# A change to a kernel

A Trainium2 kernel in raw Bass. Each change is traced through the code before it is run; then its result is given, and at the end why.

## The inputs

The reference program's inputs, by name, type and shape:

~~~text
L0_attn_x: float32 [1, 2048, 128]
L0_attn_Wq: float32 [16, 128, 64]
L0_attn_Wk: float32 [16, 128, 64]
L0_attn_Wv: float32 [16, 128, 64]
L0_attn_Wp: float32 [1024, 128]
L0_attn_bp: float32 [128]
L0_attn_rel_table: float32 [33, 16]
L0_ffn_w_gate: float32 [352, 128]
L0_ffn_w_up: float32 [352, 128]
L0_ffn_w_down: float32 [128, 352]
~~~

## The kernel

This version passes the check below. Parts that the changes do not touch are left out, as marked.

~~~python
from contextlib import ExitStack
import concourse.bass as bass
from concourse import mybir
F32 = mybir.dt.float32
F16 = mybir.dt.float16
BF16 = mybir.dt.bfloat16
I32 = mybir.dt.int32
ALU = mybir.AluOpType
ACT = mybir.ActivationFunctionType
AX = mybir.AxisListType
P = 128
T = 2048
C = 128
H = 16
D = 64
I = 352
BLOCK = 16
MAX_REL = 16
NT = T // P
NC4 = T // 512
NCH = T // 256
BAND = P + MAX_REL
VW = 2 * D + 2
BIG = 2.0 ** 100
MASK = -(2.0 ** 64)
LINE = 2 * P + MAX_REL
EPS = 1e-5
ROUND = 1.5 * 2.0 ** 22
GROUPS = []
# ... lines 30 to 33 left out
NG = len(GROUPS)
LAST_GROUP = [max(g for g in range(NG) if GROUPS[g][0] == c) for c in range(NCH)]
def group_columns(g):
    _, tiles = GROUPS[g]
    return tiles[-1][1] + tiles[-1][2]
# ... lines 39 to 49 left out
BANDED = [g for g in range(NG) if band_regions(g)]
def banded_through(g):
    return sum(1 for x in BANDED if x <= g)
def max_items(tiles):
    items = [([(i, 512 * n, 512, 0)], [4 * i + n]) for i in tiles for n in range((i + 1) // 4)]
    items += [([(i, 512 * ((i + 1) // 4), 384, 0)], [4 * i + (i + 1) // 4]) for i in tiles if i % 4 == 2]
    for keys in (256, 128):
        pair = [i for i in tiles if (i + 1) % 4 == keys // P]
        items.append(([(i, 512 * ((i + 1) // 4), keys, keys * n) for n, i in enumerate(pair)],
                      [4 * i + (i + 1) // 4 for i in pair]))
    return items
NM0 = len(max_items(range(NT // 2)))
MAX_ITEMS = max_items(range(NT // 2)) + max_items(range(NT // 2, NT))
NM = len(MAX_ITEMS)
FIRST_PARTS = ((0, 8), (8, 12), (12, 16))
FIRST_ITEMS, FIRST_ENDS = [], []
# ... lines 66 to 68 left out
NM_FIRST = len(FIRST_ITEMS)
assert NM % 2 == 0 and NM_FIRST % 2 == 0
def items_of(h):
    return MAX_ITEMS if h else FIRST_ITEMS
def part_ends(h):
    return (NM0, NM) if h else FIRST_ENDS
def tile_part(h, part):
    a, b = FIRST_PARTS[part] if h == 0 else (NT // 2 * part, NT // 2 * part + NT // 2)
    return slice(a, b)
def items_before(h, n):
    return NM_FIRST + NM * (h - 1) + n if h else n
def parts_before(h, part):
    return len(FIRST_PARTS) + 2 * (h - 1) + part if h else part
HI_LAG, LO_LAG, LAG = 1, 2, 4
NR = 4
MAX_AT = 2
SPLIT_SLOT = 6
QUANT_AT = {(1, 9): 0, (1, 12): 1, (1, 13): 2, (1, 16): 3, (1, 17): 4, (3, 9): 5, (3, 12): 6, (3, 13): 7, (3, 16): 8, (3, 17): 9,
            (7, 9): 10, (7, 16): 11, (9, 9): 12, (9, 16): 13, (11, 9): 14, (11, 16): 15, (13, 9): 16, (13, 12): 17, (13, 16): 18,
            (14, 9): 19}
ODD_USES = {1: ("proj", 1, 3), 2: ("mt", 0, 1), 7: ("tr", 0, 0), 9: ("proj", 2, 0), 11: ("mt", 1, 0), 12: ("tr", 0, 1),
            15: ("proj", 2, 1), 17: ("tr", 0, 2), 19: ("proj", 2, 2)}
EVEN_USES = {1: ("proj", 1, 3), 2: ("mt", 0, 1), 5: ("tr", -1, 3), 7: ("v", 2, 0), 9: ("proj", 2, 0), 10: ("mt", 1, 0),
             12: ("v", 2, 1), 14: ("v", 2, 2), 15: ("proj", 2, 1), 17: ("v", 2, 3), 19: ("proj", 2, 2)}
LAST_EVEN = {1: ("proj", 1, 3), 2: ("mt", 0, 1), 5: ("tr", -1, 3), 10: ("mt", 1, 0), 12: ("wt", 0, 0), 14: ("wt", 0, 1),
             17: ("wt", 0, 2)}
FIRST_HEAD = {0: ("proj", 1, 0), 1: ("proj", 1, 1), 2: ("proj", 1, 2), 3: ("mt", 0, 1), 4: ("proj", 1, 3), 7: ("v", 2, 0),
              9: ("mt", 0, 2), 11: ("proj", 2, 0), 12: ("v", 2, 1), 13: ("mt", 1, 0), 14: ("v", 2, 2), 15: ("proj", 2, 1),
              17: ("v", 2, 3), 19: ("proj", 2, 2)}
FIRST_ATTEND = (3, 4, 6, 8, 9, 11, 13, 15)
ITEM_COUNTS = [2, 1, 2, 1, 1, 2, 2, 2, 2, 3, 2, 2, 1, 2, 2, 2, 1, 2, 2, 2]
ITEMS_AT = [list(range(sum(ITEM_COUNTS[:k]), sum(ITEM_COUNTS[:k + 1]))) for k in range(NG)]
assert sum(ITEM_COUNTS) == NM
FIRST_COUNTS = [4, 4, 4, 0, 3, 3, 3, 4, 3] + [3] * 10 + [2]
assert sum(FIRST_COUNTS[:3]) == FIRST_ENDS[1] - FIRST_ENDS[0] and sum(FIRST_COUNTS[:9]) == NM_FIRST - FIRST_ENDS[0]
assert sum(FIRST_COUNTS[9:]) == sum(ITEM_COUNTS[:NG - MAX_AT])
def slot_items(u, heads):
    h, s = divmod(u, NG)
    if h == 0:
        a = sum(FIRST_COUNTS[:s]) + FIRST_ENDS[0]
        return [(0, n) if n < NM_FIRST else (1, n - NM_FIRST) for n in range(a, a + FIRST_COUNTS[s])]
    head = h if s < MAX_AT else h + 1
    return [(head, n) for n in ITEMS_AT[(s - MAX_AT) % NG]] if head < heads else []
LAST_FIRST_USE = ("mt", 0, 0)
def bank_use(u, heads=10 ** 9):
    h, s = divmod(u, NG)
    uses = FIRST_HEAD if h == 0 else LAST_EVEN if h == H - 2 else ODD_USES if h % 2 else EVEN_USES
    kind, dh, c = uses.get(s, (None, 0, 0))
    hh = h + dh
    if kind is None or hh < 0 or hh >= heads:
        return None
    return kind, hh, c
def use_before(u, heads):
    u -= 1
    while u >= 0 and not bank_use(u, heads):
        u -= 1
    return bank_use(u, heads) if u >= 0 else LAST_FIRST_USE
def layer_kernel(nc, x, wq, wk, wv, wp, bp, rel_table, w_gate, w_up, w_down, out):
    max_dram = nc.dram_tensor("max_scratch", (2, T), F16, kind="Internal").ap()
    band_dram = nc.dram_tensor("band_scratch", (2, H, LINE), F32, kind="Internal").ap()
    with ExitStack() as ctx:
        def sb(name, shape, dt=F32):
            return ctx.enter_context(nc.sbuf_tensor(name, shape, dt))
        def pb(name, cols):
            return ctx.enter_context(nc.psum_tensor(name, [P, cols], F32))
        def sem(name):
            return ctx.enter_context(nc.semaphore(name))
# ... lines 136 to 140 left out
        xt = sb("x_channels", [P, T])
# ... lines 142 to 149 left out
        x16 = sb("x_parts", [P, 2, T], F16)
# ... lines 151 to 162 left out
        on = sb("out_pair", [P, NT, P])
        mxp = sb("max_parts", [P, NT, 4])
# ... lines 165 to 179 left out
        wv16 = sb("wv_parts", [P, 2, H * D], F16)
# ... lines 181 to 183 left out
        wp_sb = sb("wp", [P, H // 2, C])
        bp_sb = sb("bp", [P, C])
# ... lines 186 to 203 left out
        s_x, s_w = units[:, 0:1], units[:, 4:5]
# ... lines 205 to 216 left out
        wq_all, wv_sb = pf[:, H * BAND:H * BAND + H * D], hf[:, 0:H * D]
        wk_all = vs[1][:].bitcast(F32)[:, 0:H * D]
        keys_in_sb = hf[:, H * D:H * D + H * BAND]
        band_rows = hf[:, 3400:3400 + 2 * LINE].rearrange("p (s j) -> p s j", s=2)
        v_bank = [st[1][:, 0:512], st[1][:, 512:1024], ov[:, 0:512], st[0][:, 512:1024]]
        top_bank = [st[0][:, 512:1024], st[1][:, 512:1024], st[0][:, 0:512]]
        TOPS = [(4, 5), (5, 8), (8, 9)]
        first_bank = [mx[:, 0:512], mx[:, 512:1024], ov[:, 0:512], misc[:, 0:512]]
        def ot(pair):
            v = vo[:].rearrange("p (q two) n -> p q (two n)", two=2)
            return v[:, bass.ds(pair, 1), 0:T].rearrange("p q n -> p (q n)")
        x_in = [sem(f"x_in{c}") for c in range(NC4)]
        w_in, wv_in, t_in, small_in = [sem("wq_in"), sem("wk_in")], sem("wv_in"), sem("t_in"), sem("small_in")
        table_in, consts = sem("table_in"), sem("consts")
        xt_ready, xt_done = sem("xt_ready"), sem("xt_done")
        stat_ready, top_ps, top_rd, bc_ps, scales_ready = (sem(n) for n in ("stat_ready", "top_ps", "top_rd", "bc_ps", "scales_ready"))
        band_ps, band_row, band_out, band_in = sem("band_ps"), sem("band_row"), sem("band_out"), sem("band_in")
        bmax_ready, xbp_ready = sem("bmax_ready"), sem("xbp_ready")
        keys_in, bkey_ready, band_done = sem("keys_in"), sem("bkey_ready"), sem("band_done")
        v_ready, v_hi, v_lo = sem("v_ready"), sem("v_hi"), sem("v_lo")
        units_ready, f_ready, all_scales = sem("units_ready"), sem("f_ready"), sem("all_scales")
        wv_high, wv_low, wv_units_ready, x_unit_ready = (sem(n) for n in ("wv_high", "wv_low", "wv_units_ready", "x_unit_ready"))
        wquant, wt_ready, wt_done = sem("wquant"), sem("wt_ready"), sem("wt_done")
        dve = sem("dve_chain")
        w_mul, w_high, w_low = sem("w_mul"), sem("w_high"), sem("w_low")
        w_place = sem("w_place")
        w_units_ready, x_high, x_low = sem("w_units_ready"), sem("x_high"), sem("x_low")
        w_loaded = [sem("w_loaded0"), sem("w_loaded1")]
        v_loaded = [sem("v_loaded0"), sem("v_loaded1")]
        proj_ready, qk_hi, qk_lo = sem("proj_ready"), sem("qk_hi_done"), sem("qk_lo_done")
        shuf = [sem(f"shuffled{c}") for c in range(2)]
        mx_filled, mx_reduced, m16_ready = sem("mx_filled"), sem("mx_reduced"), sem("m16_ready")
        mxt_ready = sem("mxt_ready")
# ... lines 250 to 262 left out
        def at(i, h, per, k):
            return i * (2 * per) + (h * per + k)
        def held(eng, value):
            if not isinstance(value, int):
                eng.compute_val(value)
            return value
        def load_w(sp, i, h):
            p = h % 2
            for n, w in enumerate((wq, wk)):
                src = w[bass.ds(i * 2 + h, 1), :, :].rearrange("o c d -> (o c) d")
                sp.dma_start(wqk[p][:, D * n:D * n + D], src).then_inc(w_loaded[p], 16)
        def shuffle_high(sp, h, half):
            p, cols = h % 2, slice(1024 * half, 1024 * half + 1024)
            both = ops[0:D, 2 + p:8:4, cols]
            sp.dma_start(both, t_hi[D:P, cols].rearrange("p (o n) -> p o n", o=1).to_broadcast([D, 2, 1024]))\
                .then_inc(shuf[half], 16)
            sp.dma_start(ma[p][0:D, cols], t_hi[0:D, cols]).then_inc(shuf[half], 16)
            sp.dma_start(ma[p][D:P, cols], t_hi[0:D, cols]).then_inc(shuf[half], 16)
        def shuffle_low(sp, h, half):
            p, cols = h % 2, slice(1024 * half, 1024 * half + 1024)
            sp.dma_start(sa[p][D:P, cols], t_lo[D:P, cols]).then_inc(shuf[half], 16)
            sp.dma_start(mb[p][0:D, cols], t_lo[0:D, cols]).then_inc(shuf[half], 16)
        def shuffle(sp, i, h, half):
            sp.wait_ge(qk_lo, at(i, h, NC4, 2 * half + 2))
            if h >= 2:
                sp.wait_ge(st_ready, at(i, h - 1, NG, 0))
            shuffle_high(sp, h, half)
            shuffle_low(sp, h, half)
        def write_max(sp, h, part):
            tiles = tile_part(h, part)
            n = tiles.stop - tiles.start
            sp.wait_ge(mt_done, parts_before(h, part) + 1)
            row = max_dram[h % 2, P * tiles.start:P * tiles.stop].rearrange("(t p) -> t p", p=P)
            sp.dma_start(row, m_rows[0:n, part, :]).then_inc(max_out[part], 16)
        def spread_max(sp, h, part):
            tiles = tile_part(h, part)
            cols = slice(P * tiles.start, P * tiles.stop)
            sp.wait_ge(max_out[part], 16 if part == 2 else 16 * (h + 1))
            if h:
                sp.wait_ge(st_ready, at(0, h - 1, NG, 1))
            row = max_dram[h % 2:h % 2 + 1, cols]
            sp.dma_start(mb[h % 2][D:P, cols], row.to_broadcast([D, cols.stop - cols.start])).then_inc(mb_done[part], 16)
        def load_v(sp, i, h):
            p = h % 2
            sp.wait_ge(v_lo, NC4 * (i + h // 2 + 1))
            if h >= 2:
                sp.wait_ge(pv_done, at(i, h - 1, NG, 0))
            pair = v16[:, NT * (h - p):NT * (h - p) + 2 * NT, :].rearrange("p (t two) w -> p t two w", two=2)
            sp.dma_start(vs[p][:].rearrange("p (t w) -> p t w", w=VW), pair[:, :, p, :]).then_inc(v_loaded[p], 16)
        def fetch(sp, i, h, more=True):
# ... lines 313 to 333 left out
        def misc_free(pe, i, event):
# ... lines 335 to 343 left out
            else:
                pe.wait_ge(tr_done, i * NC4 + ((h - 1) // 2 * NC4 + c + 1))
        def project(pe, i, h, c):
            p = h % 2
            cols = slice(512 * c, 512 * c + 512)
            if h == 0:
                pe.wait_ge(w_loaded[0], 32)
                pe.matmul(first_bank[c], wqk[0][:], xt[:, cols], start=True, stop=True).then_inc(proj_ready, 1)
                return
            pe.wait_ge(w_low, at(i, h, 1, 0))
            for n, (a, b) in enumerate(((0, 0), (0, 1), (1, 0))):
                last = pe.matmul(misc[:, 0:512], w16[:, p, a, :], x16[:, b, cols], start=(n == 0), stop=(n == 2))
            last.then_inc(proj_ready, 1)
        def project_v(pe, i, h, c, bank=None):
            bank = misc[:, 0:512] if bank is None else bank
            q = i + h // 2
            for n in range(4):
                t = slice((4 * c + n) * P, (4 * c + n) * P + P)
                for k, (a, b) in enumerate(((0, 0), (0, 1), (1, 0))):
                    last = pe.matmul(bank[:, P * n:P * n + P], x16[:, a, t], wv16[:, b, P * q:P * q + P],
                                     start=(k == 0), stop=(k == 2))
            last.then_inc(v_ready, 1)
        def max_fill(pe, i, h, n):
            p = h % 2
            segs, _ = items_of(h)[n]
            pe.wait_ge(shuf[0 if n < NM0 else 1], 80 * (h + 1))
            if h or n >= 2:
                pe.wait_ge(mx_reduced, items_before(h, n) - 1)
            bank = mx[:, 512 * (n % 2):512 * (n % 2) + 512]
            for t, key, keys, col in segs:
                end = (t + 1) * P
                own = key <= t * P < key + keys
                beside = not own and key <= t * P - MAX_REL < key + keys
                last = pe.matmul(bank[:, col:col + keys], ma[p][:, t * P:t * P + P], sa[p][:, key:key + keys],
                                 start=True, stop=not (own or beside))
                if own:
                    a = max(key, t * P - MAX_REL) if t else 0
                    b0 = a - (t * P - MAX_REL)
                    last = pe.matmul(bank[:, col + a - key:col + end - key], idb[:],
                                     bias_max[:, bass.ds(i * 2 + h, 1), b0:BAND].rearrange("p o n -> p (o n)"),
                                     start=False, stop=True)
                if beside:
                    a = t * P - MAX_REL
                    last = pe.matmul(bank[:, col + a - key:col + keys], idb[:],
                                     bias_max[:, bass.ds(i * 2 + h, 1), 0:MAX_REL].rearrange("p o n -> p (o n)"),
                                     start=False, stop=True)
            last.then_inc(mx_filled, 1)
        def turn_max(pe, i, h, part):
            tiles = tile_part(h, part)
            pe.wait_ge(m16_ready, parts_before(h, part) + 1)
            pe.matmul(misc[0:tiles.stop - tiles.start, 0:P], m16[:, tiles], id16[:], start=True, stop=True).then_inc(mt_ready, 1)
# ... lines 395 to 437 left out
        def turn_out(pe, i, h, c):
            pe.wait_ge(norm_done, at(i, h, NCH, 2 * c + 2))
            for n in range(4):
                last = pe.transpose(misc[:, P * n:P * n + P], on[:, 4 * c + n, :], id32[:])
            last.then_inc(tr_ready, 1)
        def qk_high(act, i, h, c):
            act.wait_ge(proj_ready, at(i, h, NC4, c + 1))
            if h:
                act.wait_ge(shuf[c // 2], i * 160 + 80 * h)
            act.activation(t_hi[:, 512 * c:512 * c + 512], misc[:, 0:512] if h else first_bank[c], ACT.Copy,
                           scale=s_p if h else s_q).then_inc(qk_hi, 1)
        V_SCALE = 2.0 ** -15 / C
        def v_high(act, i, h, c, bank=None):
            bank = misc[:, 0:512] if bank is None else bank
            q = i + h // 2
            act.wait_ge(v_ready, NC4 * q + c + 1)
            n = 2 * (NT * q + 4 * c)
            act.activation(v16[:, n:n + 8, 0:D], bank.rearrange("p (n d) -> p n d", d=D), ACT.Copy, scale=V_SCALE).then_inc(v_hi, 1)
        def v_low(v, i, h, c, bank=None):
            bank = misc[:, 0:512] if bank is None else bank
            q = i + h // 2
            v.wait_ge(v_hi, NC4 * q + c + 1)
            n = 2 * (NT * q + 4 * c)
            v.scalar_tensor_tensor(v16[:, n:n + 8, D + 1:2 * D + 1], bank.rearrange("p (n d) -> p n d", d=D), V_SCALE,
                                   v16[:, n:n + 8, 0:D], ALU.mult, ALU.subtract).then_inc(v_lo, 1)
        def keep_max(v, i, h, part):
            tiles = tile_part(h, part)
            n = tiles.stop - tiles.start
            v.wait_ge(mt_ready, parts_before(h, part) + 1)
            if h:
                v.wait_ge(max_out[part], 16 * h)
            v.tensor_copy(m_rows[0:n, part, :], misc[0:n, 0:P]).then_inc(mt_done, 1)
        def keep_out(v, i, h, c):
            v.wait_ge(tr_ready, i * NC4 + ((h - 1) // 2 * NC4 + c + 1))
            v.tensor_copy(ot(i + (h - 1) // 2)[:, 512 * c:512 * c + 512], misc[:, 0:512]).then_inc(tr_done, 1)
# ... lines 473 to 484 left out
        def exps(act, i, h, g):
            if g in BANDED:
                act.wait_ge(band_done, at(i, h, len(BANDED), banded_through(g)))
            else:
                act.wait_ge(st_ready, at(i, h, NG, g + 1))
            if h or g >= NR:
                act.wait_ge(lo_done, at(i, h, NG, g - NR + 1))
            n = group_columns(g)
            act.activation(pr[:, g % NR, 0:n], st[g % 2][:, 0:n], ACT.Exp, scale=exp_scale).then_inc(exp_done, 1)
        def prob_high(act, i, h, g):
            act.wait_ge(exp_done, at(i, h, NG, g + 1))
            if h or g >= 4:
                act.wait_ge(pv_done, at(i, h, NG, g - 3))
            n = group_columns(g)
            act.activation(ph[g % 4][:, 0:n], pr[:, g % NR, 0:n], ACT.Copy).then_inc(hi_done, 1)
        def split_w(pool, i, h):
            p = h % 2
            w16_free = held(pool, at(i, h - 2, NC4, NC4)) if h >= 2 else 0
            mul = held(pool, at(i, h, 1, 0))
            last = held(pool, at(i, h - 1, 1, 0)) if h >= 2 else 0
            pool.wait_ge(w_loaded[p], i * 32 + (h // 2 + 1) * 32)
            if h >= 2:
                pool.wait_ge(w_low, last)
                pool.wait_ge(proj_ready, w16_free)
            pool.tensor_tensor(w_scaled[:], wqk[p][:], w_units[:], ALU.mult).then_inc(w_mul, 1)
            pool.tensor_tensor(w16[:, p, 0, :], wqk[p][:], w_units[:], ALU.mult).then_inc(w_high, 1)
            pool.wait_ge(w_mul, mul)
            pool.wait_ge(w_high, mul)
            pool.tensor_tensor(w16[:, p, 1, :], w_scaled[:], w16[:, p, 0, :], ALU.subtract).then_inc(w_low, 1)
        def prob_low(pool, i, h, g):
            pool.wait_ge(hi_done, at(i, h, NG, g + 1))
            n = group_columns(g)
            pool.tensor_tensor(pl[g % 4][:, 0:n], pr[:, g % NR, 0:n], ph[g % 4][:, 0:n], ALU.subtract).then_inc(lo_done, 1)
        def qk_low(v, i, h, c):
            v.wait_ge(qk_hi, at(i, h, NC4, c + 1))
            cols = slice(512 * c, 512 * c + 512)
            v.scalar_tensor_tensor(t_lo[:, cols], misc[:, 0:512] if h else first_bank[c], s_p if h else s_q, t_hi[:, cols], ALU.mult, ALU.subtract)\
                .then_inc(qk_lo, 1)
        def max_reduce(v, i, h, n):
            segs, outs = items_of(h)[n]
            v.wait_ge(mx_filled, items_before(h, n) + 1)
            keys, a = segs[0][2], 512 * (n % 2)
            flat = mxp[:].rearrange("p t n -> p (t n)")
            if len(segs) == 1:
                dst, src = flat[:, outs[0]:outs[0] + 1], mx[:, a:a + keys]
            else:
                dst = flat[:, outs[0]:outs[1] + 1:outs[1] - outs[0]]
                src = mx[:, a:a + 2 * keys].rearrange("p (s k) -> p s k", k=keys)
            v.tensor_reduce(dst, src, AX.X, ALU.max).then_inc(mx_reduced, 1)
        def max_combine(v, i, h, part):
            rows = tile_part(h, part)
            v.wait_ge(mx_reduced, items_before(h, part_ends(h)[part]))
            v.tensor_reduce(mxt[:, rows], mxp[:, rows, :], AX.X, ALU.max).then_inc(mxt_ready, 1)
            v.wait_ge(mxt_ready, parts_before(h, part) + 1)
            if h:
                v.wait_ge(mt_ready, parts_before(h - 1, 2 if h == 1 and part else part) + 1)
            v.tensor_scalar(m16[:, rows], mxt[:, rows], 2.0 ** -21, None, ALU.mult, ALU.max, accum_out=mx_top[:]).then_inc(m16_ready, 1)
        def normalise(v, i, h, c):
            v.wait_ge(pv_done, at(i, h, NG, LAST_GROUP[c] + 1))
# ... lines 544 to 553 left out
        def lagged(u, lag):
            return divmod(u - lag, NG)
# ... lines 556 to 601 left out
        def quantise(v, n):
            half, step = divmod(n, 5)
            part, step = half % 2, 5 * (half // 2) + step
            a, b = ((0, 6 * C), (6 * C, 6 * C + I))[part]
            if n == 0:
                v.wait_ge(t_in, 16 * 7)
            else:
                v.wait_ge(wquant, n)
            fp4_step(v, wraw[:, a:b], wraw[:, a:b], wraw[:, a:b], wb, a, b, step).then_inc(wquant, 1)
# ... lines 611 to 619 left out
        def keep_weights(act, i, h, n):
            act.wait_ge(wt_ready, n + 1)
            if n < 2:
                act.activation(wgu[:, I * n:I * n + I], misc[:, 0:I], ACT.Copy).then_inc(wt_done, 1)
            else:
                act.activation(wd[:, 0:2, :].rearrange("p k c -> p (k c)"), misc[:, 0:2 * C], ACT.Copy)
                act.activation(wd[0:rest, 2, :], misc[0:rest, 2 * C:3 * C], ACT.Copy).then_inc(wt_done, 1)
        rest = I - 2 * P
        def attend_bank(c):
            return bank_b if c == 1 else bank_a
        def attend(pe, c, first, end):
            bank = attend_bank(c)
            if first == 0:
                if c < 2:
                    pe.wait_ge(mx_reduced, items_before(H, 0))
                else:
                    pe.wait_ge(xn_rd, c - 1 if c == 2 else c)
            for k in range(first, end):
                pe.wait_ge(tr_done, NC4 * k + c + 1)
                for t in range(4):
                    a = 512 * c + P * t
                    pe.matmul(bank[:, P * t:P * t + P], ot(k)[:, a:a + P], wp_sb[:, k, :], start=(k == t == 0), stop=False,
                              skip_group_check=True)
            if end == H // 2:
                if c == 0:
                    pe.wait_ge(xbp_ready, 1)
                for t in range(4):
                    last = pe.matmul(bank[:, P * t:P * t + P], id32[:], xb[:, 4 * c + t, :], start=False, stop=True,
                                     skip_group_check=True)
                last.then_inc(att_ready, 1)
        def bank_b_free(pe, x_kept, hid_kept):
            if x_kept:
                pe.wait_ge(xqt_rd, x_kept)
            if hid_kept:
                pe.wait_ge(hqt_rd, hid_kept)
# ... lines 655 to 665 left out
        def keep_x(act, c):
            act.wait_ge(xqt_ps, c + 1)
            if c > 1:
                act.wait_ge(gu_ps, 4 * (c - 1))
            act.activation(xqt[c % 2], bank_b if c else misc[:, 0:512], ACT.Copy).then_inc(xqt_rd, 1)
        def gate_up(pe, c, t):
            b = st[t % 2]
# ... lines 673 to 683 left out
        def silu(act, c, t):
            act.wait_ge(gu_ps, 4 * c + t + 1)
            if c:
                act.wait_ge(ha_rd, 2 * c - 1 + t // 2)
            act.activation(hid[:, I * t:I * t + I], st[t % 2][:, 0:I], ACT.Silu).then_inc(silu_rd, 1)
        n_links = [0]
        def link(v, ins):
            n_links[0] += 1
            ins.then_inc(dve, 1)
            v.wait_ge(dve, n_links[0])
        def stats(v, c, bank, ready, s):
            v.wait_ge(ready, c + 1)
            for n in range(4):
                last = v.bn_stats(bn[:, s + n, :], bank[:, P * n:P * n + P])
            link(v, last)
            for n in range(4):
                last = v.bn_aggr(mv[:, s + n, :], bn[:, s + n, :])
            last.then_inc(var_rd, 1)
        def stats_x(v, c):
            stats(v, c, attend_bank(c), att_ready, 0)
        def stats_z(v, c):
            stats(v, c, ov, z_ps, 4)
        def root(act, b, s):
            act.wait_ge(var_rd, b + 1)
            if b == 0:
                act.wait_ge(consts, EPS_SET)
            act.activation(ve[:, s:s + 4], mv[:, s:s + 4, 1], ACT.Sqrt, bias=floor[:, 1:2]).then_inc(std_rd, 1)
        def centre(v, b, s):
            v.wait_ge(std_rd, b + 1)
            link(v, v.reciprocal(rstd[:, s:s + 4], ve[:, s:s + 4]))
            v.scalar_tensor_tensor(shift[:, s:s + 4], mv[:, s:s + 4, 0], -1.0, rstd[:, s:s + 4], ALU.mult, ALU.mult).then_inc(shift_rd, 1)
        def norm_x(act, b, c):
            act.wait_ge(shift_rd, b + 1)
            for t in range(4):
                last = act.activation(xb[:, 4 * c + t, :], attend_bank(c)[:, P * t:P * t + P], ACT.Identity, bias=shift[:, t:t + 1],
                                      scale=rstd[:, t:t + 1])
            last.then_inc(xn_rd, 1)
        def norm_z(act, b, c):
            act.wait_ge(shift_rd, b + 1)
            if c > 1:
                act.wait_ge(out_sems[c - 2], 16)
            for t in range(4):
                last = act.activation(y_out[c % 2][:, P * t:P * t + P], ov[:, P * t:P * t + P], ACT.Identity,
                                      bias=shift[:, 4 + t:5 + t], scale=rstd[:, 4 + t:5 + t])
            last.then_inc(zn_rd, 1)
        def magic_add(v, a, b):
            return v.scalar_tensor_tensor(a, b, ROUND, a, ALU.add, ALU.add)
        def magic_sub(v, a, b):
            return v.scalar_tensor_tensor(a, a, ROUND, b, ALU.subtract, ALU.subtract)
        def scale_x(v, c):
            x1 = xb[:, 4 * c:4 * c + 4, :].rearrange("p t c -> p (t c)")
            v.wait_ge(xn_rd, c + 1)
            link(v, fp4_scale_step(v, x1, xmax[:], None, None, 4 * C, 0))
            v.sem_inc(xmax_rd, 1)
            link(v, fp4_inverse(v, xmax[:], xinv))
            link(v, v.reciprocal(xinv, xinv))
            fp4_divide(v, x1, xa, xinv, 4 * C).then_inc(xa_rd, 1)
        def clamp_x(act, c):
            act.wait_ge(xa_rd, c + 1)
            if c == 0:
                act.wait_ge(consts, FLOOR_SET)
            act.activation(xbb, xa, ACT.Abs, scale=2.0 ** 22).then_inc(x_abs, 1)
            act.wait_ge(x_abs, c + 1)
            act.activation(xbb, xbb, ACT.Relu, bias=floor[:, 0:1]).then_inc(x_clamp, 1)
        def round_x(v, c):
            v.wait_ge(x_clamp, c + 1)
            link(v, magic_add(v, xa, xbb))
            link(v, magic_sub(v, xa, xbb))
            if c:
                v.wait_ge(xqt_ps, c)
            v.wait_ge(xscale_rd, c + 1)
            fp4_multiply(v, xa, xq, xscale[:], 4 * C).then_inc(xq_rd, 1)
        def gated(v, c, t):
            v.wait_ge(silu_rd, 4 * c + t + 1)
            h = hid[:, I * t:I * t + I]
            v.tensor_tensor(h, h, st[t % 2][:, 512:512 + I], ALU.mult).then_inc(hid_rd, 1)
        def hid_scales(v, c, k):
            v.wait_ge(hid_rd, 4 * c + 2 * k + 2)
            if c:
                v.wait_ge(hq_rd, 2 * c - 1 + k)
            link(v, fp4_scale_step(v, tile_pair(hid, k), half_scale(amax, k), None, None, NH, 0))
            link(v, fp4_inverse(v, half_scale(amax, k), half_scale(qinv, k)))
            v.reciprocal(half_scale(qinv, k), half_scale(qinv, k)).then_inc(hscale_rd, 1)
        def factor_x(pool, c):
            pool.wait_ge(xmax_rd, c + 1)
            if c:
                pool.wait_ge(xq_rd, c)
            pool.tensor_scalar(xscale[:], xmax[:], 1.0 / 6.0, 1e-12, ALU.mult, ALU.max).then_inc(xscale_rd, 1)
        def divide_hid(pool, c, k):
            pool.wait_ge(hscale_rd, 2 * c + k + 1)
            fp4_divide(pool, tile_pair(hid, k), tile_pair(qa, k), half_scale(qinv, k), NH).then_inc(ha_rd, 1)
            pool.tensor_scalar(half_scale(qscale, k), half_scale(amax, k), 1.0 / 6.0, 1e-12, ALU.mult, ALU.max)\
                .then_inc(hfactor_rd, 1)
        def scale_hid(eng, c, k, done):
            eng.wait_ge(hr_rd, 2 * c + k + 1)
            eng.wait_ge(hfactor_rd, 2 * c + k + 1)
            if c:
                eng.wait_ge(hqt_ps, 4 * (c - 1) + 2 * k + 2)
            fp4_multiply(eng, tile_pair(qa, k), tile_pair(hq, k), half_scale(qscale, k), NH).then_inc(done, 1)
        def clamp_hid(act, c, k):
            act.wait_ge(ha_rd, 2 * c + k + 1)
            act.activation(tile_pair(qb, k), tile_pair(qa, k), ACT.Abs, scale=2.0 ** 22).then_inc(h_abs, 1)
            act.wait_ge(h_abs, 2 * c + k + 1)
            act.activation(tile_pair(qb, k), tile_pair(qb, k), ACT.Relu, bias=floor[:, 0:1]).then_inc(h_clamp, 1)
        def round_hid(v, c, k):
            v.wait_ge(h_clamp, 2 * c + k + 1)
            link(v, magic_add(v, tile_pair(qa, k), tile_pair(qb, k)))
            magic_sub(v, tile_pair(qa, k), tile_pair(qb, k)).then_inc(hr_rd, 1)
# ... lines 792 to 808 left out
        def keep_hid(act, c, t):
            bank = bank_b if t % 2 else misc
            act.wait_ge(hqt_ps, 4 * c + t + 1)
            if c:
                act.wait_ge(z_ps, c)
            act.activation(hqt[:, t, :], bank[:, 0:3 * P], ACT.Copy).then_inc(hqt_rd, 1)
        def project_down(pe, c, t):
            if t == 0 and c:
# ... lines 817 to 841 left out
        def steps(engine, eng):
            for u in range(H * NG):
                slot(engine, eng, 0, u, begin=0, end=H * NG)
                beside_heads(engine, eng, u)
# ... lines 846 to 855 left out
        def blocks(t, n):
            return t[:, 0:n].rearrange("p (b e) -> p b e", e=BLOCK)
        def wide(t, n):
            return t.rearrange("p (b o) -> p b o", o=1).to_broadcast([P, n // BLOCK, BLOCK])
        def fp4_scale_step(v, src, most, scale, inverse, n, step):
            if step == 0:
                return v.tensor_reduce(most, blocks(src, n), AX.X, ALU.max, apply_absolute_value=True)
            if step == 1:
                return v.tensor_scalar(scale, most, 1.0 / 6.0, 1e-12, ALU.mult, ALU.max)
            if step == 2:
                return v.reciprocal(most, scale)
            return v.tensor_scalar(inverse, most, 1.0 - 2.0 ** -22, None, ALU.mult)
        def fp4_inverse(v, most, divisor):
            return v.tensor_scalar(divisor, most, (1.0 + 2.0 ** -22) / 6.0, 1e-12 * (1.0 + 2.0 ** -22), ALU.mult, ALU.max)
        def fp4_divide(eng, src, a, inverse, n):
            return eng.tensor_tensor(blocks(a, n), blocks(src, n), wide(inverse, n), ALU.mult)
        def fp4_round_step(v, a, b, n, step):
            a, b = a[:, 0:n], b[:, 0:n]
            if step == 0:
                return v.tensor_scalar(b.bitcast(I32), a.bitcast(I32), 0x7F800000, None, ALU.bitwise_and)
            if step == 1:
                return v.tensor_scalar(b, b, 1.0, 1.5 * 2.0 ** 22, ALU.max, ALU.mult)
            return v.tensor_tensor(a, a, b, ALU.add if step == 2 else ALU.subtract)
        def fp4_multiply(eng, a, dst, scale, n):
            return eng.tensor_tensor(blocks(dst, n), blocks(a, n), wide(scale, n), ALU.mult)
        NH = 2 * I
        def tile_pair(t, k):
            return t[:, NH * k:NH * k + NH]
        def half_scale(t, k):
            return t[:, NH // BLOCK * k:NH // BLOCK * (k + 1)]
        STATS = [NC4 + 2, NC4 + 4, NC4 + 5]
        def find_top(pe, r):
            a, b = TOPS[r]
            if r == 0:
                pe.wait_ge(consts, PICK_SET)
            if r == 2:
                pe.wait_ge(xt_done, NC4)
            pe.wait_ge(stat_ready, STATS[r])
            pe.matmul(top_bank[r][0:b - a, 0:P], stat[:, a:b], id32[:], start=True, stop=True).then_inc(top_ps, 1)
        def spread_tops(pe, r):
            n = TOPS[r][1] - TOPS[r][0]
            pe.wait_ge(top_rd, r + 1)
            pe.matmul(top_bank[r][:, 0:n], ones[0:n, :], top_diag[0:n, 0:n] if n > 1 else top_row[0:1, :],
                      start=True, stop=True).then_inc(bc_ps, 1)
        def largest(v, r):
            n = TOPS[r][1] - TOPS[r][0]
            v.wait_ge(top_ps, r + 1)
            if n > 1:
                link(v, v.tensor_reduce(top_row[0:n], top_bank[r][0:n, 0:P], AX.X, ALU.max))
                v.tensor_scalar(top_diag[0:n, 0:n], id32[0:n, 0:n], top_row[0:n], None, ALU.mult).then_inc(top_rd, 1)
            else:
                v.tensor_reduce(top_row[0:1], top_bank[r][0:1, 0:P], AX.X, ALU.max).then_inc(top_rd, 1)
        def spread_top(r):
            return top_bank[r][:, 0:TOPS[r][1] - TOPS[r][0]]
        STAT_SET, PICK_SET, IDS_SET, ROWS_SET, MAX_SET, V_SET, FLOOR_SET, EPS_SET = 2, 7, 12, 10, 13, 17, 18, 19
# ... lines 911 to 913 left out
        def _(sp):
            for c in range(NC4):
                tokens = x[0, 512 * c:512 * c + 512].rearrange("(t p) c -> p t c", p=P)
                sp.dma_start(xb[:, 4 * c:4 * c + 4, :], tokens).then_inc(x_in[c], 16)
            load_w(sp, 0, 0)
            for n, (dst, w) in enumerate(((wq_all, wq), (wk_all, wk))):
                sp.dma_start(dst, w.rearrange("h c d -> (h c d)").rearrange("(p n) -> p n", p=P)).then_inc(w_in[n], 16)
            sp.wait_ge(band_row, 2)
            sp.dma_start(band_dram.rearrange("s h j -> h s j"), band_rows[0:H]).then_inc(band_out, 16)
            sp.dma_start(wv_sb.rearrange("c (h d) -> c h d", h=H), wv.rearrange("h c d -> c h d")).then_inc(wv_in, 16)
            load_w(sp, 0, 1)
            sp.wait_ge(band_out, 16)
            for s, dst, done in ((1, bands_in.rearrange("p (h c) -> p h c", h=H), band_in), (0, keys_in_sb.rearrange("p (h c) -> p h c", h=H), keys_in)):
                line = bass.AP(tensor=band_dram.tensor, offset=s * H * LINE, ap=[[1, P], [LINE, H], [1, BAND]])
                sp.dma_start(dst, line).then_inc(done, 16)
            for half in range(2):
                sp.wait_ge(qk_hi, 2 * half + 2)
                shuffle_high(sp, 0, half)
                sp.wait_ge(qk_lo, 2 * half + 2)
                shuffle_low(sp, 0, half)
            write_max(sp, 0, 0)
            spread_max(sp, 0, 0)
            load_v(sp, 0, 0)
            fetch(sp, 0, 1)
            sp.wait_ge(w_place, 1)
# ... lines 939 to 954 left out
        def _(pool):
# ... lines 956 to 976 left out
            pool.memset(mxp[:], -BIG).then_inc(consts, 1)
            for p in range(2):
                pool.wait_ge(consts, MAX_SET + p)
                pool.memset(sc[p][D:P, :], -(2.0 ** 15)).then_inc(consts, 1)
            pool.wait_ge(consts, MAX_SET + 2)
            pool.memset(v16[:, :, D:D + 1], 1.0).then_inc(consts, 1)
            pool.memset(v16[:, :, VW - 1:VW], 0.0).then_inc(consts, 1)
            pool.memset(floor[:, 0:1], -ROUND).then_inc(consts, 1)
            pool.memset(floor[:, 1:2], EPS).then_inc(consts, 1)
            pool.wait_ge(w_units_ready, 1)
            split_w(pool, 0, 1)
            pool.wait_ge(xt_ready, NC4)
            pool.wait_ge(small_in, 32)
            pool.tensor_tensor(xb[:], xb[:], bp_sb[:].rearrange("p (o c) -> p o c", o=1).to_broadcast([P, NT, C]),
                               ALU.add).then_inc(xbp_ready, 1)
            pool.wait_ge(proj_ready, NC4)
            pool.wait_ge(x_low, 1)
            pool.memset(wraw, 0.0).then_inc(w_place, 1)
            steps("pool", pool)
# ... lines 996 to 1013 left out
            divide_hid(pool, 3, 0)
            divide_hid(pool, 3, 1)
            scale_hid(pool, 3, 0, hq_rd)
        @block.scalar
        def _(act):
            act.dma_start(table[0:2 * MAX_REL + 1, :], rel_table).then_inc(table_in, 16)
            for c in range(NC4):
                act.wait_ge(xt_ready, c + 1)
                act.activation(xt[:, 512 * c:512 * c + 512], st[c % 2][:, 0:512], ACT.Copy).then_inc(xt_done, 1)
            act.dma_start(bp_sb[:], bp.rearrange("(o c) -> o c", o=1).to_broadcast([P, C])).then_inc(small_in, 16)
            act.dma_start(wp_sb[:], wp.rearrange("(q p) c -> p q c", p=P)).then_inc(small_in, 16)
            act.wait_ge(x_unit_ready, 1)
            act.wait_ge(xt_done, NC4)
            act.activation(x16[:, 0, :], xt[:], ACT.Copy, scale=s_x).then_inc(x_high, 1)
            act.wait_ge(scales_ready, 1)
            for c in range(NC4):
                qk_high(act, 0, 0, c)
            act.wait_ge(wv_units_ready, 1)
            act.activation(wv16[:, 0, :], wv_sb, ACT.Copy, scale=s_w).then_inc(wv_high, 1)
            act.wait_ge(f_ready, 1)
            act.wait_ge(band_in, 16)
            turned = bands_in.rearrange("p (h c) -> p h c", h=H)[:, :, ::-1]
            act.activation(bias_max[:], turned, ACT.Copy, scale=f_scale).then_inc(bmax_ready, 1)
            act.wait_ge(keys_in, 16)
            turned = keys_in_sb.rearrange("p (h c) -> p h c", h=H)[:, :, ::-1]
            act.activation(bias_keys[:], turned, ACT.Copy, scale=f_scale).then_inc(bkey_ready, 1)
            for c in range(NC4):
                if c == 0:
                    act.wait_ge(consts, V_SET)
                v_high(act, 0, 0, c, v_bank[c])
            act.wait_ge(all_scales, 1)
            act.reg_load(exp_scale, k8[0:1, 1:2].bitcast(I32))
            steps("act", act)
            root(act, 0, 0)
            norm_x(act, 0, 0)
            clamp_x(act, 0)
# ... lines 1050 to 1112 left out
        def _(pe):
# ... lines 1114 to 1117 left out
            for c in range(NC4):
                pe.wait_ge(x_in[c], 16)
                if c >= 2:
                    pe.wait_ge(xt_done, c - 1)
                for n in range(4):
                    last = pe.transpose(st[c % 2][:, P * n:P * n + P], xb[:, 4 * c + n, :], id32[:])
                last.then_inc(xt_ready, 1)
            pe.wait_ge(band_row, 2)
            find_top(pe, 0)
            pe.wait_ge(xt_done, 1)
            project(pe, 0, 0, 0)
            spread_tops(pe, 0)
            for c in range(1, NC4):
                pe.wait_ge(xt_done, c + 1)
                project(pe, 0, 0, c)
            find_top(pe, 1)
            spread_tops(pe, 1)
            find_top(pe, 2)
            spread_tops(pe, 2)
            pe.wait_ge(consts, IDS_SET)
            pe.wait_ge(bmax_ready, 1)
            pe.wait_ge(qk_lo, NC4)
            for n in range(FIRST_ENDS[0]):
                max_fill(pe, 0, 0, n)
            turn_max(pe, 0, 0, 0)
            pe.wait_ge(x_low, 1)
            pe.wait_ge(wv_low, 1)
            for c in range(NC4):
                project_v(pe, 0, 0, c, v_bank[c])
            steps("pe", pe)
            attend(pe, 1, 0, 3)
            attend(pe, 1, 3, 6)
            attend(pe, 1, 6, 8)
            attend(pe, 2, 0, 3)
            attend(pe, 2, 3, 6)
            turn_x(pe, 0)
            weigh(pe, 0, H - 1, NG - 4)
            weigh(pe, 0, H - 1, NG - 3)
# ... lines 1156 to 1215 left out
        def _(v):
# ... lines 1217 to 1245 left out
            link(v, v.tensor_scalar(floor, tops[:, 3:4], 2.0 / C, 1.0 / C, ALU.mult, ALU.max))
            link(v, v.scalar_tensor_tensor(bound, tops[:, 1:3], top_x, floor.to_broadcast([P, 2]), ALU.mult, ALU.max))
            link(v, v.reciprocal(inv, bound))
            link(v, v.tensor_scalar(s_q[0:D], inv[0:D, 0:1], 2.0 ** 15 / C, None, ALU.mult))
            link(v, v.tensor_scalar(s_q[D:P], inv[D:P, 1:2], 2.0 ** 15 / C, None, ALU.mult))
            v.sem_inc(scales_ready, 1)
            link(v, v.scalar_tensor_tensor(f_scale, inv[:, 0:1], D ** 0.5 * (2.0 ** 15 / C) ** 2, inv[:, 1:2],
                                        ALU.mult, ALU.mult))
            v.sem_inc(f_ready, 1)
            qk_low(v, 0, 0, 0)
            qk_low(v, 0, 0, 1)
            v.wait_ge(wv_in, 16)
            v.tensor_reduce(stat[:, 8:9], wv_sb, AX.X, ALU.max, apply_absolute_value=True).then_inc(stat_ready, 1)
            largest(v, 2)
            qk_low(v, 0, 0, 2)
            qk_low(v, 0, 0, 3)
            v.wait_ge(bc_ps, 3)
            link(v, v.tensor_scalar(top_v, spread_top(2), 1e-30, None, ALU.max))
            link(v, v.reciprocal(units[:, 4:5], top_v))
            link(v, v.tensor_scalar(units[:, 4:5], units[:, 4:5], 2.0 ** 15, None, ALU.mult))
            v.sem_inc(wv_units_ready, 1)
            v.wait_ge(x_high, 1)
            v.scalar_tensor_tensor(x16[:, 1, :], xt[:], s_x, x16[:, 0, :], ALU.mult, ALU.subtract).then_inc(x_low, 1)
            link(v, v.reciprocal(units[:, 1:4], tops[:, 1:4]))
            link(v, v.tensor_scalar(units[:, 1:4], units[:, 1:4], 2.0 ** 15, None, ALU.mult))
            for n in range(2):
                link(v, v.tensor_scalar(w_units[:, D * n:D * n + D], pick[:, 0:1].to_broadcast([P, D]), 0.0, units[:, n + 1:n + 2],
                                     ALU.mult, ALU.add))
                link(v, v.scalar_tensor_tensor(s_p[D * n:D * n + D], tops[D * n:D * n + D, n + 1:n + 2], 2.0 ** -30,
                                            tops[D * n:D * n + D, 0:1], ALU.mult, ALU.mult))
            link(v, v.tensor_tensor(s_p, s_p, s_q, ALU.mult))
            v.sem_inc(w_units_ready, 1)
            v.wait_ge(wv_high, 1)
            v.scalar_tensor_tensor(wv16[:, 1, :], wv_sb, s_w, wv16[:, 0, :], ALU.mult, ALU.subtract).then_inc(wv_low, 1)
            link(v, v.scalar_tensor_tensor(e_scale, bound[:, 0:1], D ** -0.5 * (C / 2.0 ** 15) ** 2, bound[:, 1:2],
                                        ALU.mult, ALU.mult))
            link(v, v.scalar_tensor_tensor(un_v, top_x, C / 2.0 ** 15, top_v, ALU.mult, ALU.mult))
            v.sem_inc(all_scales, 1)
            v.wait_ge(consts, V_SET)
            for n in range(FIRST_ENDS[0]):
                max_reduce(v, 0, 0, n)
            max_combine(v, 0, 0, 0)
            keep_max(v, 0, 0, 0)
            for c in range(NC4):
                v_low(v, 0, 0, c, v_bank[c])
            v.wait_ge(bkey_ready, 1)
            steps("dve", v)
            centre(v, 0, 0)
            scale_x(v, 0)
            stats_x(v, 1)
            centre(v, 1, 0)
            round_x(v, 0)
            scale_x(v, 1)
            round_x(v, 1)
# ... lines 1300 to 1350 left out
_INS = ['L0_attn_x', 'L0_attn_Wq', 'L0_attn_Wk', 'L0_attn_Wv', 'L0_attn_Wp', 'L0_attn_bp', 'L0_attn_rel_table',
        'L0_ffn_w_gate', 'L0_ffn_w_up', 'L0_ffn_w_down']
_OUTS = [((1, T, C), 'float32')]
def kernel(**inputs):
# ... lines 1355 to 1360 left out
    for name in _INS:
        a = _np.ascontiguousarray(inputs[name])
        arrays[f"in_{name}_dram"] = a
        args.append(nc.dram_tensor(f"in_{name}_dram", a.shape, _mybir.dt.from_np(a.dtype), kind="ExternalInput").ap())
    for i, (shape, dtype) in enumerate(_OUTS):
        dt = _mybir.dt.from_np(_np.dtype(dtype))
        args.append(nc.dram_tensor(f"out_{i}_dram", shape, dt, kind="ExternalOutput").ap())
# ... lines 1368 to 1372 left out
~~~

## The check

Each version is built for the chip and then run in the instruction-level simulator with its race detector on. The run must end, and the outputs must be finite and agree with the reference within bounds. A version can fail by a data race, a semaphore race, a deadlock, NaN or inf, wrong values, a read of memory that it has not written, or a refusal by the build. The simulator fills memory that was never written with NaN and refuses most reads of bytes that still belong to an earlier tile. The race detector takes semaphore waits and drains, with what follows from them, as order. Queue order serves between TensorE's matmuls and transposes, except in the row-tile case below; on another engine it does not order a compute instruction's write after an earlier compute instruction's read, whatever the distance. It also counts as data races, when nothing orders them, two engines on one PSUM bank and 32-partition quadrant, reads included; two matmuls from different row tiles of one tiling mode into one bank and quadrant; and two Pool instructions in which different Q7 cores both read or both write the same 16 partitions, the cores being counted from each operand's start partition. A wait on an engine's compute instruction covers its earlier compute instructions. Most reads of SBUF or PSUM bytes last written under another tensor's name are refused, padding included.

## Change 1, to the kernel above

~~~diff
--- before.py
+++ after.py
@@ -92,20 +92,22 @@
              12: ("v", 2, 1), 14: ("v", 2, 2), 15: ("proj", 2, 1), 17: ("v", 2, 3), 19: ("proj", 2, 2)}
 LAST_EVEN = {1: ("proj", 1, 3), 2: ("mt", 0, 1), 5: ("tr", -1, 3), 10: ("mt", 1, 0), 12: ("wt", 0, 0), 14: ("wt", 0, 1),
              17: ("wt", 0, 2)}
-FIRST_HEAD = {0: ("proj", 1, 0), 1: ("proj", 1, 1), 2: ("proj", 1, 2), 3: ("mt", 0, 1), 4: ("proj", 1, 3), 7: ("v", 2, 0),
-              9: ("mt", 0, 2), 11: ("proj", 2, 0), 12: ("v", 2, 1), 13: ("mt", 1, 0), 14: ("v", 2, 2), 15: ("proj", 2, 1),
+FIRST_HEAD = {0: ("proj", 1, 0), 1: ("proj", 1, 1), 2: ("mt", 0, 1), 3: ("proj", 1, 2), 4: ("proj", 1, 3), 7: ("v", 2, 0),
+              8: ("mt", 0, 2), 11: ("proj", 2, 0), 12: ("v", 2, 1), 13: ("mt", 1, 0), 14: ("v", 2, 2), 15: ("proj", 2, 1),
               17: ("v", 2, 3), 19: ("proj", 2, 2)}
 FIRST_ATTEND = (3, 4, 6, 8, 9, 11, 13, 15)
 ITEM_COUNTS = [2, 1, 2, 1, 1, 2, 2, 2, 2, 3, 2, 2, 1, 2, 2, 2, 1, 2, 2, 2]
 ITEMS_AT = [list(range(sum(ITEM_COUNTS[:k]), sum(ITEM_COUNTS[:k + 1]))) for k in range(NG)]
 assert sum(ITEM_COUNTS) == NM
-FIRST_COUNTS = [4, 4, 4, 0, 3, 3, 3, 4, 3] + [3] * 10 + [2]
-assert sum(FIRST_COUNTS[:3]) == FIRST_ENDS[1] - FIRST_ENDS[0] and sum(FIRST_COUNTS[:9]) == NM_FIRST - FIRST_ENDS[0]
-assert sum(FIRST_COUNTS[9:]) == sum(ITEM_COUNTS[:NG - MAX_AT])
+IN_FRONT = 6
+FIRST_COUNTS = [3, 3, 3, 2, 3, 3, 3, 2, 3, 2, 3, 3, 2, 3, 3, 3, 2, 3, 3, 2]
+assert sum(FIRST_COUNTS[:2]) + IN_FRONT == FIRST_ENDS[1] - FIRST_ENDS[0]
+assert sum(FIRST_COUNTS[:8]) + IN_FRONT == NM_FIRST - FIRST_ENDS[0]
+assert sum(FIRST_COUNTS[8:]) == sum(ITEM_COUNTS[:NG - MAX_AT])
 def slot_items(u, heads):
     h, s = divmod(u, NG)
     if h == 0:
-        a = sum(FIRST_COUNTS[:s]) + FIRST_ENDS[0]
+        a = sum(FIRST_COUNTS[:s]) + FIRST_ENDS[0] + IN_FRONT
         return [(0, n) if n < NM_FIRST else (1, n - NM_FIRST) for n in range(a, a + FIRST_COUNTS[s])]
     head = h if s < MAX_AT else h + 1
     return [(head, n) for n in ITEMS_AT[(s - MAX_AT) % NG]] if head < heads else []
@@ -237,6 +239,7 @@
         units_ready, f_ready, all_scales = sem("units_ready"), sem("f_ready"), sem("all_scales")
         wv_high, wv_low, wv_units_ready, x_unit_ready = (sem(n) for n in ("wv_high", "wv_low", "wv_units_ready", "x_unit_ready"))
         wquant, wt_ready, wt_done = sem("wquant"), sem("wt_ready"), sem("wt_done")
+        x_scaled, wv_scaled = sem("x_scaled"), sem("wv_scaled")
         dve = sem("dve_chain")
         w_mul, w_high, w_low = sem("w_mul"), sem("w_high"), sem("w_low")
         w_place = sem("w_place")
@@ -921,11 +924,11 @@
             sp.wait_ge(band_row, 2)
             sp.dma_start(band_dram.rearrange("s h j -> h s j"), band_rows[0:H]).then_inc(band_out, 16)
             sp.dma_start(wv_sb.rearrange("c (h d) -> c h d", h=H), wv.rearrange("h c d -> c h d")).then_inc(wv_in, 16)
-            load_w(sp, 0, 1)
             sp.wait_ge(band_out, 16)
             for s, dst, done in ((1, bands_in.rearrange("p (h c) -> p h c", h=H), band_in), (0, keys_in_sb.rearrange("p (h c) -> p h c", h=H), keys_in)):
                 line = bass.AP(tensor=band_dram.tensor, offset=s * H * LINE, ap=[[1, P], [LINE, H], [1, BAND]])
                 sp.dma_start(dst, line).then_inc(done, 16)
+            load_w(sp, 0, 1)
             for half in range(2):
                 sp.wait_ge(qk_hi, 2 * half + 2)
                 shuffle_high(sp, 0, half)
@@ -983,6 +986,20 @@
             pool.memset(v16[:, :, VW - 1:VW], 0.0).then_inc(consts, 1)
             pool.memset(floor[:, 0:1], -ROUND).then_inc(consts, 1)
             pool.memset(floor[:, 1:2], EPS).then_inc(consts, 1)
+            scaled = on[:].rearrange("p t n -> p (t n)")
+            pool.wait_ge(x_unit_ready, 1)
+            pool.wait_ge(xt_done, NC4)
+            pool.tensor_scalar(scaled, xt[:], s_x, None, ALU.mult).then_inc(x_scaled, 1)
+            pool.wait_ge(x_scaled, 1)
+            pool.wait_ge(x_high, 1)
+            pool.wait_ge(f_ready, 1)
+            pool.tensor_tensor(x16[:, 1, :], scaled, x16[:, 0, :], ALU.subtract).then_inc(x_low, 1)
+            pool.wait_ge(wv_units_ready, 1)
+            pool.wait_ge(x_low, 1)
+            pool.tensor_scalar(scaled[:, 0:H * D], wv_sb, s_w, None, ALU.mult).then_inc(wv_scaled, 1)
+            pool.wait_ge(wv_scaled, 1)
+            pool.wait_ge(wv_high, 1)
+            pool.tensor_tensor(wv16[:, 1, :], scaled[:, 0:H * D], wv16[:, 0, :], ALU.subtract).then_inc(wv_low, 1)
             pool.wait_ge(w_units_ready, 1)
             split_w(pool, 0, 1)
             pool.wait_ge(xt_ready, NC4)
@@ -1020,23 +1037,23 @@
             for c in range(NC4):
                 act.wait_ge(xt_ready, c + 1)
                 act.activation(xt[:, 512 * c:512 * c + 512], st[c % 2][:, 0:512], ACT.Copy).then_inc(xt_done, 1)
-            act.dma_start(bp_sb[:], bp.rearrange("(o c) -> o c", o=1).to_broadcast([P, C])).then_inc(small_in, 16)
-            act.dma_start(wp_sb[:], wp.rearrange("(q p) c -> p q c", p=P)).then_inc(small_in, 16)
             act.wait_ge(x_unit_ready, 1)
             act.wait_ge(xt_done, NC4)
             act.activation(x16[:, 0, :], xt[:], ACT.Copy, scale=s_x).then_inc(x_high, 1)
             act.wait_ge(scales_ready, 1)
             for c in range(NC4):
                 qk_high(act, 0, 0, c)
-            act.wait_ge(wv_units_ready, 1)
-            act.activation(wv16[:, 0, :], wv_sb, ACT.Copy, scale=s_w).then_inc(wv_high, 1)
             act.wait_ge(f_ready, 1)
             act.wait_ge(band_in, 16)
             turned = bands_in.rearrange("p (h c) -> p h c", h=H)[:, :, ::-1]
             act.activation(bias_max[:], turned, ACT.Copy, scale=f_scale).then_inc(bmax_ready, 1)
+            act.wait_ge(wv_units_ready, 1)
+            act.activation(wv16[:, 0, :], wv_sb, ACT.Copy, scale=s_w).then_inc(wv_high, 1)
             act.wait_ge(keys_in, 16)
             turned = keys_in_sb.rearrange("p (h c) -> p h c", h=H)[:, :, ::-1]
             act.activation(bias_keys[:], turned, ACT.Copy, scale=f_scale).then_inc(bkey_ready, 1)
+            act.dma_start(bp_sb[:], bp.rearrange("(o c) -> o c", o=1).to_broadcast([P, C])).then_inc(small_in, 16)
+            act.dma_start(wp_sb[:], wp.rearrange("(q p) c -> p q c", p=P)).then_inc(small_in, 16)
             for c in range(NC4):
                 if c == 0:
                     act.wait_ge(consts, V_SET)
@@ -1124,26 +1141,31 @@
                 last.then_inc(xt_ready, 1)
             pe.wait_ge(band_row, 2)
             find_top(pe, 0)
-            pe.wait_ge(xt_done, 1)
-            project(pe, 0, 0, 0)
             spread_tops(pe, 0)
-            for c in range(1, NC4):
+            for c in range(NC4):
                 pe.wait_ge(xt_done, c + 1)
                 project(pe, 0, 0, c)
-            find_top(pe, 1)
-            spread_tops(pe, 1)
+                if c == 1:
+                    find_top(pe, 1)
+                    spread_tops(pe, 1)
             find_top(pe, 2)
             spread_tops(pe, 2)
             pe.wait_ge(consts, IDS_SET)
             pe.wait_ge(bmax_ready, 1)
             pe.wait_ge(qk_lo, NC4)
-            for n in range(FIRST_ENDS[0]):
+            for n in range(FIRST_ENDS[0] + 2):
                 max_fill(pe, 0, 0, n)
             turn_max(pe, 0, 0, 0)
             pe.wait_ge(x_low, 1)
             pe.wait_ge(wv_low, 1)
-            for c in range(NC4):
-                project_v(pe, 0, 0, c, v_bank[c])
+            project_v(pe, 0, 0, 0, v_bank[0])
+            max_fill(pe, 0, 0, FIRST_ENDS[0] + 2)
+            max_fill(pe, 0, 0, FIRST_ENDS[0] + 3)
+            project_v(pe, 0, 0, 1, v_bank[1])
+            max_fill(pe, 0, 0, FIRST_ENDS[0] + 4)
+            project_v(pe, 0, 0, 2, v_bank[2])
+            max_fill(pe, 0, 0, FIRST_ENDS[0] + 5)
+            project_v(pe, 0, 0, 3, v_bank[3])
             steps("pe", pe)
             attend(pe, 1, 0, 3)
             attend(pe, 1, 3, 6)
@@ -1264,8 +1286,6 @@
             link(v, v.reciprocal(units[:, 4:5], top_v))
             link(v, v.tensor_scalar(units[:, 4:5], units[:, 4:5], 2.0 ** 15, None, ALU.mult))
             v.sem_inc(wv_units_ready, 1)
-            v.wait_ge(x_high, 1)
-            v.scalar_tensor_tensor(x16[:, 1, :], xt[:], s_x, x16[:, 0, :], ALU.mult, ALU.subtract).then_inc(x_low, 1)
             link(v, v.reciprocal(units[:, 1:4], tops[:, 1:4]))
             link(v, v.tensor_scalar(units[:, 1:4], units[:, 1:4], 2.0 ** 15, None, ALU.mult))
             for n in range(2):
@@ -1275,19 +1295,25 @@
                                             tops[D * n:D * n + D, 0:1], ALU.mult, ALU.mult))
             link(v, v.tensor_tensor(s_p, s_p, s_q, ALU.mult))
             v.sem_inc(w_units_ready, 1)
-            v.wait_ge(wv_high, 1)
-            v.scalar_tensor_tensor(wv16[:, 1, :], wv_sb, s_w, wv16[:, 0, :], ALU.mult, ALU.subtract).then_inc(wv_low, 1)
+            v.wait_ge(consts, V_SET)
+            for n in range(FIRST_ENDS[0]):
+                max_reduce(v, 0, 0, n)
+            max_combine(v, 0, 0, 0)
+            max_reduce(v, 0, 0, FIRST_ENDS[0])
+            keep_max(v, 0, 0, 0)
             link(v, v.scalar_tensor_tensor(e_scale, bound[:, 0:1], D ** -0.5 * (C / 2.0 ** 15) ** 2, bound[:, 1:2],
                                         ALU.mult, ALU.mult))
             link(v, v.scalar_tensor_tensor(un_v, top_x, C / 2.0 ** 15, top_v, ALU.mult, ALU.mult))
             v.sem_inc(all_scales, 1)
-            v.wait_ge(consts, V_SET)
-            for n in range(FIRST_ENDS[0]):
-                max_reduce(v, 0, 0, n)
-            max_combine(v, 0, 0, 0)
-            keep_max(v, 0, 0, 0)
-            for c in range(NC4):
-                v_low(v, 0, 0, c, v_bank[c])
+            max_reduce(v, 0, 0, FIRST_ENDS[0] + 1)
+            v_low(v, 0, 0, 0, v_bank[0])
+            max_reduce(v, 0, 0, FIRST_ENDS[0] + 2)
+            max_reduce(v, 0, 0, FIRST_ENDS[0] + 3)
+            v_low(v, 0, 0, 1, v_bank[1])
+            max_reduce(v, 0, 0, FIRST_ENDS[0] + 4)
+            v_low(v, 0, 0, 2, v_bank[2])
+            max_reduce(v, 0, 0, FIRST_ENDS[0] + 5)
+            v_low(v, 0, 0, 3, v_bank[3])
             v.wait_ge(bkey_ready, 1)
             steps("dve", v)
             centre(v, 0, 0)
~~~

### Trace

1. Hunks in order.
   - Schedule tables: `FIRST_HEAD` swaps slots 2 and 3 and moves `("mt", 0, 2)` from slot 9 to 8. `IN_FRONT = 6` and a new `FIRST_COUNTS` change `slot_items`.
   - Two new semaphores, `x_scaled` and `wv_scaled`.
   - SP: `load_w(sp, 0, 1)` moves behind the band DMAs (`wqk[1]`, `w_loaded[1]`).
   - Pool: four instructions take over `x_low` and `wv_low`, with `on` as scratch (`scaled`).
   - ACT: the `bp_sb`/`wp_sb` loads move later, and `wv_high` moves behind `bmax_ready`.
   - PE: `find_top(1)` goes between projections; six more max items come ahead of `steps`, four of them mixed with `project_v`.
   - DVE: the two low-part subtractions go; max reductions and `v_low` interleave; `all_scales` comes later.

2. Item counts. For tiles 0..7 `max_items` gives 6 + 2 + 1 + 1 = 10, so `NM0` = 10. Tiles 8..15 give 22 + 2 + 1 + 1 = 26, so `NM` = 36. The lines filling `FIRST_ITEMS` are left out; splitting by `FIRST_PARTS` would give 10, 9+1+1+1 = 12 and 13+1+1+1 = 16, hence ends 10, 22, 38. Assertions: 3+3+6 = 12 = 22-10. The first eight counts sum to 22, and 22+6 = 28 = 38-10. The last twelve sum to 32, and 36 less the last two counts (2+2) is 32. All hold.

3. Slots. Slot 0 takes items 16..18, slot 1 takes 19..21, and slot 2 begins at 22. Part 1 ends in slot 1 and its `mt` stands in slot 2; previously the pair was slot 2 and slot 3. Part 2 ends in slot 7 with `mt` in slot 8; previously 8 and 9. Head 1 items 0..9 finish in slot 11 (3+2+3+3 = 11 items) and `("mt", 1, 0)` stays in slot 13. Where `slot` calls `max_combine` is left out; the relation between items and `mt` is kept. The printed part of `use_before` derives the previous user of `misc` from the table, so the swap follows.

4. Can the PE and DVE prologues lock up? PE fills items 0..11; `max_fill` waits `mx_reduced` >= n-1, so item 10 needs 9 and item 11 needs 10. DVE reduces 0..9 first, then `max_combine` raises `m16_ready` to 1, then reduces 10. `turn_max` needs `m16_ready` 1, and `keep_max` needs `mt_ready` 1. Closed up to there.
   Next, `project_v` 0; fill 12 needs 11 (item 10 reduced before `keep_max`). Fill 13 needs 12, given by `max_reduce(v, 0, 0, FIRST_ENDS[0] + 1)` ahead of `v_low` 0. `v_low` 0 needs `v_hi` 1, from `v_ready` 1, already issued. DVE reduces 12 and 13; `project_v` 1 precedes fill 14, which needs 13. `v_low` 1 needs `v_ready` 2, issued before fill 14. Fill 15 needs 14, and `project_v` 2 is ahead of it. `max_reduce` 15 and `v_low` 3 end the list. Slot 0's item 16 needs 15, and DVE reaches 16. No cycle.

5. Operands of items 10..15. `pe.wait_ge(shuf[0 if n < NM0 else 1], 80 * (h + 1))` makes item 10 wait for half 1; items below 10 already waited for half 0. SP issues both halves before `write_max(sp, 0, 0)`, so SP does not wait for `turn_max` first. Each half has 3 + 2 DMAs = 80. Head 1's increments need `qk_lo` above 4, from projections inside `steps`, so they cannot meet this wait.

6. PSUM. Items alternate between the two `mx` banks, parity by n; both held projections 0 and 1, freed by `pe.wait_ge(qk_lo, NC4)`. `project_v` uses the two `st[1]` banks, `ov` and `st[0][:, 512:1024]`. DVE read `spread_top(0)` and `spread_top(1)` before `scales_ready`, hence before `m16_ready`, which PE waited on. `v_low` reads a bank only after `v_hi`. No two engines meet in a bank.

7. Combine against item 10. `max_combine` part 0 reads `mxp` rows 0..7; item 10 writes flat index 32 or more (row 8 up). Disjoint.

8. `find_top(1)` earlier. It waits `stat_ready` 8 and writes `st[1][:, 512:1024]`, while ACT copies from columns 0:512, another bank. Could statistics 7 and 8 depend on projections 2 and 3? Their DVE lines are left out; the sources printed are `wq_all` and `wk_all`, whose loads precede the `band_row` wait on SP. `qk_low` comes after `scales_ready`. ACT's `qk_high` follows `scales_ready` too, so no printed line needs projection 2 ahead of round 1.

9. Pool reads. `xt` is covered by `xt_done` 4 and `s_x` by `x_unit_ready`. `x_scaled` orders the write of `scaled` before its read, and `x_high` covers `x16[:, 0, :]`. `wv_sb` was waited for by DVE (`wv_in`) before `wv_units_ready`, which also covers `s_w`; DVE's later writes go to `units[:, 1:4]`, other bytes. `pool.wait_ge(x_low, 1)` orders the second write of `scaled` after the first subtraction's read. `wv_scaled` and `wv_high` close the last one. All are SBUF operands on 128 partitions, so each Q7 core keeps its 16 partitions; no PSUM operand, which the Trainium skill's GPSIMD page forbids. The mixed fp32 minus fp16 into fp16 has the form `split_w` uses. Multiply then subtract in fp32 keeps the values.

10. Is `on` free? `scaled` is 2048 fp32 wide, equal to NT*P. Its printed later writer is the normalisation, after `v.wait_ge(pv_done, ...)`; PE gets there past `pe.wait_ge(wv_low, 1)`, whose increment sits on Pool's last read of `scaled`. Same tensor name. Whether a hidden view lies on `on` cannot be seen; `bands_in` needs 16*144 = 2304 columns and would not fit in it.

11. Removed DVE waits on `x_high` and `wv_high`. Who overwrites `xt` afterwards? `wraw` is cleared after `proj_ready` and `x_low` on Pool, and `x_low` now includes the ACT read through `x_high`. `wv_sb` in `hf` is reused in `steps`; ACT gets there through `v_ready`, behind `wv_low`, which covers Pool's and ACT's reads. Orders survive.

12. ACT order. `wv_units_ready` comes from DVE after `qk_low` 3 and `bc_ps` 3; PE supplies both without `bmax_ready`. `small_in` is now issued after `bkey_ready`; Pool waits for it only after `wv_low` and `w_low`, and ACT's path to it needs nothing from Pool past those. Pool's 32 is both DMAs in full. `wp_sb` reads come after `lo_done` increments, behind Pool's `small_in` wait. `all_scales` needs `mt_ready` 1, which needs no `v_high`. SP's moved load waits only for `band_out`.

13. `link` counts in emission order on DVE alone, so moving the `e_scale` and `un_v` links keeps each target right. `bound`, `top_x` and `top_v` have no printed writer in between.

14. Weighing: no printed line yields a fault. The riskiest new access is Pool's scratch in `on`, closed by `x_scaled`, `x_low`, `wv_scaled` and the chain `wv_low` to `pv_done`. What remains open is placement inside `slot` and hidden views. The forecast is a pass.

Verdict before the run: it passes the check (chance of passing: 82 in 100).

### Result

The version passed the check. It also gave the right result on a Trainium2 chip.

## Why change 1 passed

A near version failed with a data race:

~~~text
RaceCondition: Single-core race (core 0)
WRITE(max_parts) without proper synchronization with prior op WRITE(max_parts) which is Pool instruction #19, but this WRITE is only synchronized with Pool instructions through #18.
Prior Instruction I-587 :  PL Memset out=[dt.float32@max_parts_set:[[64, 128], [1, 64]]] mode=Const constant=4051697664  update:S[consts]++1
Current Instruction I-17575 : DVE TensorReduce wait:S[mx_filled]>=1 out=[dt.float32@max_parts_set+12:[[64, 128], [1, 1]]] in=[dt.float32@max_scores_set:[[1024, 128], [1, 512]]] op=AluOpType.max axis=AxisListType.X  update:S[mx_reduced]++1
~~~

From that version to this one:

~~~diff
--- before.py
+++ after.py
@@ -1296,4 +1296,5 @@
             link(v, v.tensor_tensor(s_p, s_p, s_q, ALU.mult))
             v.sem_inc(w_units_ready, 1)
+            v.wait_ge(consts, V_SET)
             for n in range(FIRST_ENDS[0]):
                 max_reduce(v, 0, 0, n)
@@ -1306,5 +1307,4 @@
             v.sem_inc(all_scales, 1)
             max_reduce(v, 0, 0, FIRST_ENDS[0] + 1)
-            v.wait_ge(consts, V_SET)
             v_low(v, 0, 0, 0, v_bank[0])
             max_reduce(v, 0, 0, FIRST_ENDS[0] + 2)
~~~

The place most easily broken is the first write to `mxp` by DVE. Pool fills that buffer with `pool.memset(mxp[:], -BIG)`, which brings `consts` to 13: `pool.wait_ge(consts, MAX_SET + p)` follows it, with `MAX_SET` = 13. The change pulls the max reductions ahead of the `e_scale` and `un_v` links, so the guard has to move with them. It does: `v.wait_ge(consts, V_SET)` (17) stands before `for n in range(FIRST_ENDS[0])`.

The near version had that wait only before `v_low(v, 0, 0, 0, v_bank[0])`. The message names the pair: I-587, the memset of `max_parts`, Pool #19, and I-17575, a DVE reduction waiting for `mx_filled` >= 1. DVE was ordered only through Pool #18. That order likely came through PE's `pe.wait_ge(consts, IDS_SET)`, value 12, one increment short. In the original kernel the same V_SET wait stood before the reductions.

The rule comes from the check's text and the message: a write needs a semaphore path to the earlier write on another engine. The wait adds no cycle in the printed lines, since Pool's first wait on a DVE result there, `x_unit_ready`, follows these memsets. Without the wait, a late memset could replace maxima with -BIG; not run on the chip.

The trace in hindsight. The forecast was right, but no step tested the deciding access. Step 4 recounted fills and reductions correctly, and step 7 compared only DVE's accesses to `mxp`; Pool's memset and the moved V_SET wait appear nowhere, step 1 included.

Step 14 is false: "The riskiest new access is Pool's scratch in `on`"; the near run shows it is the first reduction into `mxp`, kept by `consts` 17 over 13.

Step 12 is false in "waits only for `band_out`": `sp.wait_ge(band_row, 2)` also stands ahead.

Steps 2, 3, 8, 10 and 11 rest partly on left-out lines (`FIRST_ITEMS`, `slot`, statistics, views, reuse). The pass settles the doubts about placement in `slot` and views on `on` for the simulator, and the chip run gave the right result.

To carry over. When reductions into a buffer pre-filled by another engine move earlier, count which increment marks the fill and check that a wait reaching it stands before the first reduction; a wait one increment lower, reached through a third engine, does not cover it.
